# A change to a kernel

A Trainium2 kernel in raw Bass. Each change is traced through the code before it is run; then its result is given, and at the end why.

## The inputs

The reference program's inputs, by name, type and shape:

~~~text
x: float32 [50000, 96]
src: int32 [50000]
dst: int32 [50000]
edge_attr_4: float32 [50000, 4]
L1_gnn_W_node: float32 [96, 96]
L1_gnn_b_node: float32 [96]
L1_gnn_g_node: float32 [96]
L1_gnn_beta_node: float32 [96]
L1_gnn_W_edge: float32 [4, 96]
L1_gnn_b_edge: float32 [96]
L1_gnn_g_edge: float32 [96]
L1_gnn_beta_edge: float32 [96]
L1_gnn_W_msg: float32 [288, 96]
L1_gnn_b_msg: float32 [96]
L1_gnn_g_msg: float32 [96]
L1_gnn_beta_msg: float32 [96]
~~~

## The kernel

This version passes the check below. Parts that the changes do not touch are left out, as marked.

~~~python
import concourse.bass as bass
from concourse import mybir
from contextlib import ExitStack
F32 = mybir.dt.float32
I32 = mybir.dt.int32
ALU = mybir.AluOpType
ACT = mybir.ActivationFunctionType
AXX = mybir.AxisListType.X
P = 128
N = 50000
E = 50000
C = 96
ED = 4
EPS = 1e-5
W = 4
NODE_GROUPS = 98
NWIN = W * NODE_GROUPS
NPAD = NWIN * P
FULL_WIN = N // P
REST = N - FULL_WIN * P
T = 8
EDGE_GROUPS = 50
EPAD = EDGE_GROUPS * T * P
PAD_DST = NPAD
DUMP = NPAD + 1
TABLE_ROWS = NPAD + 1 + P
R = 15
ROW_GROUPS = FULL_WIN // R
CHUNK = E // (2 * EDGE_GROUPS)
NCHUNK = 2 * EDGE_GROUPS
SLOTS = 2
WP_E = 96
ROW = C + 2
HI, LO = 13, 32
A1 = C + 1
NACC = 2
# ... lines 37 to 43 left out
def wait(engine, sem, value):
    if not (isinstance(value, int) and value <= 0):
        engine.wait_ge(sem, value)
def is_last(i, n):
    return isinstance(i, int) and i == n - 1
def program(nc, x, src_g, dst_g, dst_row, dst_line, ea_t, ea_g, valid, w_node, b_node, g_node, beta_node, w_edge, b_edge,
            g_edge, beta_edge, w_msg, b_msg, g_msg, beta_msg, out):
    h1_tab = nc.dram_tensor("h1_tab", [N, C], F32, kind="Internal").ap()
    p_tab = nc.dram_tensor("p_tab", [NPAD, C], F32, kind="Internal").ap()
    q_tab = nc.dram_tensor("q_tab", [NPAD + 1, C], F32, kind="Internal").ap()
    sums = [nc.dram_tensor(f"sums{a}", [TABLE_ROWS, A1], F32, kind="Internal").ap() for a in range(NACC)]
    edge_rows = nc.dram_tensor("edge_rows", [EPAD, ROW], F32, kind="Internal").ap()
    src_p = nc.dram_tensor("src_p", [P, EDGE_GROUPS * T], I32, kind="Internal").ap()
    dst_q = nc.dram_tensor("dst_q", [P, EDGE_GROUPS * T], I32, kind="Internal").ap()
    msgs = [nc.dram_tensor(f"msgs{a}", [TABLE_ROWS, C], F32, kind="Internal").ap() for a in range(NACC)]
    whole = ExitStack()
    with whole:
        def keep(name, shape, dt=F32):
            return whole.enter_context(nc.sbuf_tensor(name, shape, dt))
        x1 = keep("x1", [P, NWIN * C])
        ident = keep("ident", [P, P])
        ones = keep("ones", [P, P])
        earlier = keep("earlier", [P, P])
        eps = keep("eps", [P, 1])
        dump_row = keep("dump_row", [P, 1])
        w_cat = keep("w_cat", [A1, 3 * C])
# ... lines 70 to 74 left out
        rows4 = keep("rows4", [P, 4 * C])
        kept = keep("kept", [P, NODE_GROUPS, 3 * W])
        grams = keep("grams", [C, 2, A1])
        starts = keep("starts", [1, 416], I32)
        flag = keep("flag", [1, 1], I32)
        line = keep("line", [P, P])
        v = Shared()
        v.edge_rows, v.src_p, v.dst_q, v.dst_line = edge_rows, src_p, dst_q, dst_line
        v.starts, v.flag, v.line, v.ea_g = starts, flag, line, ea_g
        v.x, v.src_g, v.dst_g, v.dst_row = x, src_g, dst_g, dst_row
        v.ea_t, v.valid, v.w_node, v.b_node = ea_t, valid, w_node, b_node
        v.g_node, v.beta_node, v.w_edge, v.b_edge = g_node, beta_node, w_edge, b_edge
        v.g_edge, v.beta_edge, v.w_msg, v.b_msg = g_edge, beta_edge, w_msg, b_msg
        v.g_msg, v.beta_msg, v.out, v.h1_tab = g_msg, beta_msg, out, h1_tab
        v.p_tab, v.q_tab, v.sums, v.msgs = p_tab, q_tab, sums, msgs
        v.x1, v.ident, v.ones, v.earlier = x1, ident, ones, earlier
        v.eps, v.dump_row, v.w_cat, v.w_ef = eps, dump_row, w_cat, w_ef
        v.w_e, v.be, v.ge, v.bte = w_e, be, ge, bte
        v.gn, v.btn, v.gm, v.btm = gn, btn, gm, btm
# ... lines 94 to 101 stand in the diff
    edges(nc, v, second=True)
    norm_rows_phase(nc, v)
    nodes(nc, v, last=True)
def setup_phase(nc, v):
    H = 2
    STEPS = ROW_GROUPS // H
    span = R * C
    main = FULL_WIN * P
    with ExitStack() as st:
        def sb(name, shape, dt=F32):
            return st.enter_context(nc.sbuf_tensor(name, shape, dt))
        def sem(name):
# ... lines 114 to 120 stand in the diff
        ids, consts = sem("ids"), sem("consts")
        weights, weights2 = sem("weights"), sem("weights2")
        x_in = [sem(f"x_in{u}") for u in range(H)]
        h_out = [sem(f"h_out{u}") for u in range(H)]
# ... lines 125 to 131 stand in the diff
        steps = STEPS
        with nc.Block() as block:
            @block.sync
            def _(sp):
                for dst, s in ((v.w_cat[0:C, 0:C], v.w_msg[0:C, :]), (v.w_cat[0:C, C:2 * C], v.w_msg[C:2 * C, :]),
                               (v.w_cat[0:C, 2 * C:], v.w_node[:, :]), (v.w_ef[:, :], v.w_msg[2 * C:3 * C, :]),
                               (v.w_e[:, :], v.w_edge[:, :]), (v.w_cat[C:A1, 2 * C:], v.b_node.rearrange("(a n) -> a n", a=1)),
                               (v.be, v.b_edge.rearrange("(n a) -> n a", a=1)), (v.ge, v.g_edge.rearrange("(n a) -> n a", a=1)),
# ... lines 140 to 143 left out
                    sp.dma_start(dst, s).then_inc(weights, 16)
                def step(i):
                    for u in range(H):
                        g = H * i + u
                        wait(sp, x_free, g - H + 1)
                        sp.dma_start(xin[:, u, :], xv[:, bass.ds(g * span, span)]).then_inc(x_in[u], 16)
                loop(sp, steps, step)
                sp.wait_ge(x_free, ROW_GROUPS)
                sp.dma_start(xin[0:REST, 0, 0:C], v.x[main:N, :]).then_inc(rest_in, 16)
            @block.gpsimd
            def _(pool):
                pool.memset(v.ident[:, :], 0.0).then_inc(ids, 1)
# ... lines 156 to 185 stand in the diff
                    last = dve.bn_stats(bn[0:rows, u, r, :], xi[0:rows, r * C:(r + 1) * C])
                last.then_inc(chain, 1)
                m = [mom[0:rows, k, 0:nrow] for k in range(8)]
                me, se, mo, so = (bn[0:rows, u, 0:nrow, k] for k in (1, 2, 4, 5))
                wait(dve, chain, 5 * g + 1)
                dve.tensor_tensor(m[0], me, mo, ALU.add)
                dve.tensor_tensor(m[1], me, mo, ALU.subtract)
                dve.tensor_tensor(m[2], se, so, ALU.add).then_inc(chain, 1)
                wait(dve, chain, 5 * g + 2)
                dve.scalar_tensor_tensor(m[3], m[1], 0.25, m[1], ALU.mult, ALU.mult).then_inc(chain, 1)
                wait(dve, chain, 5 * g + 3)
                dve.scalar_tensor_tensor(m[4], m[2], 1.0 / C, m[3], ALU.mult, ALU.add).then_inc(var_ready, 1)
                wait(dve, std_ready, g + 1)
                dve.reciprocal(m[6], m[5]).then_inc(chain, 1)
                wait(dve, chain, 5 * g + 4)
                dve.scalar_tensor_tensor(m[7], m[0], -0.5, m[6], ALU.mult, ALU.mult).then_inc(chain, 1)
                wait(dve, chain, 5 * g + 5)
                wait(dve, h_out[u], 16 * stores)
                for r in range(nrow):
                    last = dve.tensor_scalar(xo[0:rows, r * C:(r + 1) * C], xi[0:rows, r * C:(r + 1) * C],
                                             m[6][:, r:r + 1], m[7][:, r:r + 1], ALU.mult, ALU.add)
                last.then_inc(x_free, 1)
            @block.vector
            def _(dve):
                dve.memset(v.w_cat[C:A1, 0:C], 0.0).then_inc(pads, 1)
                dve.memset(pad_row, -1e30).then_inc(pads, 1)
                def step(i):
                    for u in range(H):
                        norm(dve, P, R, xin[:, u, :], xout[:, u, :], u, H * i + u, x_in[u], 16 * (i + 1), i)
                loop(dve, steps, step)
                norm(dve, REST, 1, xin[:, 0, :], xout[:, 0, :], 0, ROW_GROUPS, rest_in, 16, STEPS)
            @block.scalar
            def _(act):
# ... lines 219 to 225 stand in the diff
                                   bias=v.eps[0:rows, :]).then_inc(std_ready, 1)
                def step(i):
                    for u in range(H):
                        g = H * i + u
                        root(P, R, g)
                        wait(act, x_free, g + 1)
                        act.activation(xout[:, u, :], xout[:, u, :], ACT.Relu).then_inc(h_ready, 1)
                        wait(act, h_ready, g + 1)
                        act.dma_start(hv[:, bass.ds(g * span, span)], xout[:, u, :]).then_inc(h_out[u], 16)
                loop(act, steps, step)
                root(REST, 1, ROW_GROUPS)
                act.wait_ge(x_free, ROW_GROUPS + 1)
                act.activation(xout[0:REST, 0, 0:C], xout[0:REST, 0, 0:C], ACT.Relu).then_inc(h_ready, 1)
                act.wait_ge(h_ready, ROW_GROUPS + 1)
                act.dma_start(v.h1_tab[main:N, :], xout[0:REST, 0, 0:C]).then_inc(rest_out, 16)
# ... lines 241 to 246 stand in the diff
        def sem(name):
            return st.enter_context(nc.semaphore(name + "p"))
        def part(dt, lo, n, rows=P):
            t = v.x1[0:rows, lo:lo + n]
            return t if dt == F32 else t.bitcast(dt)
        dg, sg, da, db = (part(I32, k * NT, NT) for k in range(4))
        hi, lo, t0, t1, t2, t3 = (part(I32, (4 + k) * NT, NT) for k in range(6))
        hif, lof, up = (part(F32, (10 + k) * NT, NT) for k in range(3))
# ... lines 255 to 257 left out
        base = 14 * NT + NT * (HI + LO) // 2
# ... lines 259 to 261 left out
        cnt, incl, one, sc = part(F32, o, 416, 1), part(F32, o + 416, 416, 1), part(F32, o + 832, 416, 1), part(F32, o + 1248, 8, 1)
# ... lines 263 to 265 left out
        loaded, chain, hot, crossed, moved, summed, stored = (sem(n) for n in ("loaded", "chain", "hot", "crossed", "moved", "summed", "stored"))
        with nc.Block() as block:
            @block.sync
            def _(sp):
                sp.dma_start(dg, v.dst_g).then_inc(loaded, 16)
                sp.dma_start(sg, v.src_g).then_inc(loaded, 16)
                sp.dma_start(da, v.dst_line[:, 0:EPAD].rearrange("a (p c) -> (a p) c", p=P)).then_inc(loaded, 16)
                sp.dma_start(db, v.dst_line[:, 1:EPAD + 1].rearrange("a (p c) -> (a p) c", p=P)).then_inc(loaded, 16)
                sp.wait_ge(crossed, 1)
                for k in range(T):
                    sp.dma_start(blocks[:, k * HI * LO:(k + 1) * HI * LO],
                                 cross[k * HI:(k + 1) * HI, k * LO:(k + 1) * LO]).then_inc(moved, 16)
                sp.wait_ge(stored, 32)
            @block.scalar
            def _(act):
                act.wait_ge(chain, 12)
                act.dma_start(v.src_p, t0).then_inc(stored, 16)
                act.dma_start(v.dst_q, t3).then_inc(stored, 16)
                act.wait_ge(stored, 32)
            @block.vector
            def _(dve):
# ... lines 287 to 330 left out
                def step(i):
                    m = pe.matmul(ps[0:T * HI, 0:T * LO], oh_hi[:, bass.ds(i * T * HI, T * HI)],
                                  oh_lo[:, bass.ds(i * T * LO, T * LO)], start=isinstance(i, int) and i == 0,
                                  stop=is_last(i, EDGE_GROUPS), skip_group_check=True)
                    if is_last(i, EDGE_GROUPS):
                        m.then_inc(summed, 1)
# ... lines 337 to 341 left out
        def sem(name):
            return st.enter_context(nc.semaphore(name + "e"))
# ... lines 344 to 399 left out
class Messages:
    def __init__(self, nc, v, st, got, gotq, msg, gathered, msg_free):
        def sb(name, shape):
            return st.enter_context(nc.sbuf_tensor(name + "m", shape, F32))
        def sem(name):
            return st.enter_context(nc.semaphore(name + "m"))
        def bank(name, n=1):
            return st.enter_context(nc.psum_tensor(name + "m", [P, n * 512], F32))
# ... lines 408 to 411 left out
        self.ps_ef, self.ps_msg, self.ps_gram = bank("ps_ef", self.HB), bank("ps_msg", self.HB), bank("ps_gram")
        self.ea_in, self.ef_mm, self.ef_relu, self.msg_mm, self.with_p, self.with_q, self.ready, self.gram_done, self.ones, self.out = (
            sem(n) for n in ("ea_in", "ef_mm", "ef_relu", "msg_mm", "with_p", "with_q", "ready", "gram_done", "ones", "out"))
# ... lines 415 to 433 left out
    def gram(self, pe, i, u, k):
        first = isinstance(i, int) and i == 0 and u == 0 and k == 0
        end = is_last(i, EDGE_GROUPS // 2) and u == 1 and k == T - 1
        m = pe.matmul(self.ps_gram[0:C, 0:A1], self.msg(u, k, 0, C), self.msg(u, k, 0, A1), start=first, stop=end,
                      skip_group_check=True)
        if k == T - 1:
            m.then_inc(self.gram_done, 1)
    def edge_relu(self, act, g):
        HB = self.HB
        for h in range(HB):
            wait(act, self.ef_mm, HB * g + h + 1)
            wait(act, self.msg_mm, HB * (g - 1) + h + 1)
            act.activation(self.ef[:, h * 512:h * 512 + 512], self.ps_ef[0:C, h * 512:h * 512 + 512], ACT.Relu,
                           bias=self.v.be).then_inc(self.ef_relu, 1)
# ... lines 448 to 457 left out
    def message_relu(self, act, g, u):
        for h in range(self.HB):
            wait(act, self.with_q, self.HB * g + h + 1)
            self.msg_free(act, g)
            act.activation(self.msg(u, slice(4 * h, 4 * h + 4), 0, C), self.got[:, u, 4 * h:4 * h + 4, 0:C],
                           ACT.Relu).then_inc(self.ready, 1)
    def finish_dve(self, dve):
        dve.wait_ge(self.gram_done, EDGE_GROUPS)
        dve.tensor_copy(self.v.grams[:, 1, :], self.ps_gram[0:C, 0:A1]).then_inc(self.out, 1)
        dve.wait_ge(self.out, 1)
def gather_phase(nc, v, second):
    H = 2
    STEPS = EDGE_GROUPS // H
    tag = "g2" if second else "g1"
    with ExitStack() as st:
        def sb(name, shape, dt=F32):
            return st.enter_context(nc.sbuf_tensor(name + tag, shape, dt))
        def sem(name):
            return st.enter_context(nc.semaphore(name + tag))
        idx = [sb("src", [P, H, T], I32), sb("row", [P, H, T], I32)]
        dst = sb("dst", [P, H, T], I32)
        got = sb("got", [P, H, T, C if second else ROW])
        gotq = sb("gotq", [P, H, T, C]) if second else None
        rows = sb("rows", [P, H, T, ROW]) if second else got
        idx_in = [sem(f"idx_in{u}") for u in range(H)]
        gathered = [sem(f"gathered{u}") for u in range(H)]
        stored = [sem(f"stored{u}") for u in range(H)]
        dst_set, turn, ready = sem("dst_set"), sem("turn"), sem("ready")
        tables = [v.p_tab, v.q_tab] if second else [v.h1_tab]
        indices = [v.src_p, v.dst_q] if second else [v.src_g]
        NI = len(tables)
        def msg(u, k, c0, c1):
            return rows[:, u, k, c0:c1]
        if second:
            m = Messages(nc, v, st, got, gotq, msg, gathered, lambda act, g: wait(act, m.gram_done, g - 1))
        else:
            es = EdgeStats(nc, v, st, 0)
        with nc.Block() as block:
            @block.sync
            def _(sp):
                def loads(i, u):
                    wait(sp, gathered[u], 16 * NI * T * i)
                    wait(sp, dst_set, 2 * i + u - 1)
                    g = 2 * i + u
                    for ix, src in zip(idx, indices):
                        sp.dma_start(ix[:, u, :], src[:, bass.ds(g * T, T)]).then_inc(idx_in[u], 16)
                    sp.dma_start(dst[:, u, :], v.dst_g[:, bass.ds(g * T, T)]).then_inc(idx_in[u], 16)
                    if second:
                        m.load(sp, g)
                    else:
                        es.load(sp, i, u)
                def store(i, u):
                    g = 2 * i + u
                    if second:
                        wait(sp, m.ready, m.HB * (g + 1))
                    else:
                        wait(sp, gathered[u], 16 * T * (i + 1))
                    wait(sp, dst_set, g + 1)
                    sp.dma_start(v.edge_rows[bass.ds(g * T * P, T * P), :].rearrange("(p k) c -> p (k c)", p=P),
                                 rows[:, u, :, :].rearrange("p k c -> p (k c)")).then_inc(stored[u], 16)
                loads(0, 0)
                def step(i):
                    loads(i, 1)
                    store(i, 0)
                    if not is_last(i, STEPS):
                        loads(i + 1, 0)
                    store(i, 1)
                loop(sp, STEPS, step)
                if not second:
                    es.finish_sp(sp)
                for u in range(H):
                    sp.wait_ge(stored[u], 16 * STEPS)
            @block.gpsimd
            def _(pool):
                def step(i):
                    for u in range(H):
                        wait(pool, idx_in[u], 16 * (NI + 1) * (i + 1))
                        if second:
                            wait(pool, m.ready, m.HB * (2 * i + u - 1))
# ... lines 537 to 546 left out
            def _(dve):
                for u in range(H):
                    dve.memset(rows[:, u, :, C:A1], 1.0).then_inc(ready, 1)
                def step(i):
                    for u in range(H):
                        wait(dve, idx_in[u], 16 * (NI + 1) * (i + 1))
                        wait(dve, stored[u], 16 * i)
                        dve.tensor_copy(rows[:, u, :, A1], dst[:, u, :]).then_inc(dst_set, 1)
                        if second:
                            m.add_parts(dve, i, u)
                        else:
                            es.take(dve, i, u)
# ... lines 559 to 580 left out
                def step(i):
                    for u in range(H):
                        if second:
                            m.edge_relu(act, 2 * i + u)
                            wait(act, stored[u], 16 * i)
                            m.message_relu(act, 2 * i + u, u)
                        else:
                            es.relus(act, i, u)
# ... lines 589 to 592 left out
    H = 2
    STEPS = EDGE_GROUPS // H
# ... lines 595 to 599 left out
        def sb(name, shape, dt=F32):
            return st.enter_context(nc.sbuf_tensor(name + tag, shape, dt))
        def sem(name):
            return st.enter_context(nc.semaphore(name + tag))
        def bank(name, n=1):
            return st.enter_context(nc.psum_tensor(name + tag, [P, n * 512], F32))
        src, dst, rows = (sb(n, [P, H, T], I32) for n in ("src", "dst", "rows"))
# ... lines 607 to 615 left out
            tot = sb("tot", [P, H, T, C])
# ... lines 617 to 631 left out
        totals, copied, turn, ready = (sem(n) for n in ("totals", "copied", "turn", "ready"))
# ... lines 633 to 688 left out
                def step(i):
                    gather(i, 1)
                    scatter(i, 0)
                    if not is_last(i, STEPS):
                        gather(i + 1, 0)
                    scatter(i, 1)
# ... lines 695 to 775 left out
                def step(i):
                    for u in range(H):
                        if second:
                            m.edge_relu(act, H * i + u)
                            m.message_relu(act, H * i + u, u)
                        else:
                            es.relus(act, i, u)
# ... lines 783 to 785 left out
def scattered_node_phase(nc, v, last):
    H = 2
    STEPS = NODE_GROUPS // H
# ... lines 789 to 791 left out
    WP = W * P
    with ExitStack() as st:
        def sb(name, shape, dt=F32):
            return st.enter_context(nc.sbuf_tensor(name + tag, shape, dt))
        def sem(name):
            return st.enter_context(nc.semaphore(name + tag))
        def bank(name, n=1):
            return st.enter_context(nc.psum_tensor(name + tag, [P, n * 512], F32))
        xs = sb("xs", [P, H, W, C])
        sa, sb_ = sb("sa", [P, H, W, width]), sb("sb", [P, H, W, width])
        xn = sb("xn", [P, H, W, C])
        ht = sb("ht", [A1, H, WP])
        ps_t, ps_o = bank("ps_t", H), bank("ps_o", H if last else W)
        mine = sb("mine", [P, H, 3 * W])
        y = sb("y", [P, H, W, C if last else A1])
        if last:
            fin = sb("fin", [P, H, W, C])
        else:
            pq = sb("pq", [P, H, W, 2 * C])
            bn, mom = sb("bn", [P, H, W, 6]), sb("mom", [P, H, 8, W])
# ... lines 812 to 817 left out
        stored = [sem(f"stored{u}") for u in range(H)]
        xw = v.x[0:FULL_WIN * P, :].rearrange("(w p) f -> p w f", p=P)
# ... lines 820 to 824 left out
        with nc.Block() as block:
# ... lines 826 to 946 left out
            def _(pe):
                if not last:
                    pe.wait_ge(ready, H)
                def step(i):
                    for u in range(H):
# ... lines 952 to 965 left out
                        else:
# ... lines 967 to 972 left out
                            for w in range(W):
                                first = isinstance(i, int) and i == 0 and u == 0 and w == 0
                                end = is_last(i, STEPS) and u == H - 1 and w == W - 1
                                m = pe.matmul(ps_gram[0:C, 0:A1], y[:, u, w, 0:C], y[:, u, w, :], start=first, stop=end,
                                              skip_group_check=True)
# ... lines 978 to 980 left out
            def _(act):
                def step(i):
                    for u in range(H):
# ... lines 984 to 991 left out
                        if last:
# ... lines 993 to 996 left out
                            if is_last(i, STEPS) and u == H - 1:
                                k = FULL_WIN - W * g
                                act.dma_start(v.out[W * g * P:FULL_WIN * P, :].rearrange("(w p) f -> p w f", p=P),
                                              fin[:, u, 0:k, :]).then_inc(stored[u], 16)
                                act.dma_start(v.out[FULL_WIN * P:N, :], fin[0:REST, u, k, :]).then_inc(stored[u], 16)
                            else:
                                act.dma_start(v.out[bass.ds(g * WP, WP), :].rearrange("(w p) f -> p w f", p=P),
                                              fin[:, u, :, :]).then_inc(stored[u], 16)
                        else:
                            o = ps_o[:, :].rearrange("p (w c) -> p w c", w=W)
                            wait(act, stored[u], 32 * i)
                            act.activation(pq[:, u, :, :], o[:, :, 0:2 * C], ACT.Copy).then_inc(pq_ready, 1)
                            wait(act, gram_done, g - 1)
                            act.activation(y[:, u, :, 0:C], o[:, :, 2 * C:3 * C], ACT.Relu).then_inc(y_ready, 1)
                            wait(act, pq_ready, g + 1)
                            for t, part in ((v.p_tab, pq[:, u, :, 0:C]), (v.q_tab, pq[:, u, :, C:2 * C])):
                                act.dma_start(t[bass.ds(g * WP, WP), :].rearrange("(p w) f -> p w f", w=W), part
                                              ).then_inc(stored[u], 16)
# ... lines 1015 to 1020 stand in the diff
        scrap = st.enter_context(nc.sbuf_tensor("scrap_n", [C, C], F32))
        ps = st.enter_context(nc.psum_tensor("ps_rows", [P, 512], F32))
        chain, std_ready, diag_ready, rows_mm = (st.enter_context(nc.semaphore(n)) for n in ("chain_n", "std_n", "diag_n", "rows_n"))
        s = v.small
        with nc.Block() as block:
            @block.vector
            def _(dve):
                n = [0]
# ... lines 1029 to 1051 left out
            def _(act):
                for l in range(2):
                    act.wait_ge(chain, 8 * l + 4)
                    act.activation(s[:, 9 * l + 4:9 * l + 5], s[:, 9 * l + 3:9 * l + 4], ACT.Sqrt, bias=v.eps[0:C, :]).then_inc(std_ready, 1)
            @block.tensor
            def _(pe):
                pe.wait_ge(diag_ready, 4)
                pe.matmul(ps[:, 0:4 * C], v.ones[0:C, :], diag[:, :, :].rearrange("p k c -> p (k c)"),
                          start=True, stop=True).then_inc(rows_mm, 1)
# ... lines 1061 to 1070 left out
    valid = np.zeros((1, NPAD), np.float32)
# ... lines 1072 to 1091 left out
~~~

## The check

Each version is built for the chip and then run in the instruction-level simulator with its race detector on. The run must end, and the outputs must be finite and agree with the reference within bounds. A version can fail by a data race, a semaphore race, a deadlock, NaN or inf, wrong values, a read of memory that it has not written, or a refusal by the build. The simulator fills memory that was never written with NaN and refuses most reads of bytes that still belong to an earlier tile.

## Change 1, to the kernel above

~~~diff
--- before.py
+++ after.py
@@ -94,8 +94,10 @@
         v.small, v.rows4, v.kept, v.grams = small, rows4, kept, grams
         setup_phase(nc, v)
         plan_phase(nc, v)
-        layers(nc, v, fast=False)
+        layers(nc, v, fast=True)
 def layers(nc, v, fast):
+    if not fast:
+        zero_phase(nc, v)
     edges, nodes = (gather_phase, sorted_node_phase) if fast else (scatter_phase, scattered_node_phase)
     edges(nc, v, second=False)
     nodes(nc, v, last=False)
@@ -114,7 +116,6 @@
             return st.enter_context(nc.semaphore(name))
         xin = v.x1[:, 0:H * span].rearrange("p (u c) -> p u c", u=H)
         xout = v.x1[:, H * span:2 * H * span].rearrange("p (u c) -> p u c", u=H)
-        zero = v.x1[:, 2 * H * span:2 * H * span + 32 * A1]
         pad_row = v.x1[0:1, 17000:17000 + C]
         bn = sb("bn", [P, H, R, 6])
         mom = sb("mom", [P, 8, R])
@@ -125,7 +126,7 @@
         chain, var_ready, std_ready, xn_ready, h_ready = (sem(n) for n in ("chain", "var_ready", "std_ready", "xn_ready", "h_ready"))
         x_free = sem("x_free")
         pads = sem("pads")
-        zeroed = sem("zeroed")
+        padded = sem("padded")
         rest_in, rest_out = sem("rest_in"), sem("rest_out")
         xv = v.x[0:main, :].rearrange("(p t) f -> p (t f)", p=P)
         hv = v.h1_tab[0:main, :].rearrange("(p t) f -> p (t f)", p=P)
@@ -156,30 +157,19 @@
                 pool.memset(v.earlier[:, :], 1.0).then_inc(ids, 1)
                 pool.memset(v.ones[:, :], 1.0).then_inc(ids, 1)
                 pool.memset(v.eps[:, :], EPS).then_inc(ids, 1)
-                pool.memset(zero, 0.0).then_inc(ids, 1)
                 pool.iota(v.dump_row[:, :], [[0, 1]], base=DUMP, channel_multiplier=1,
                           allow_small_or_imprecise_dtypes=True).then_inc(ids, 1)
                 pool.iota(v.line[:, :], [[1, P]], base=0, channel_multiplier=0,
                           allow_small_or_imprecise_dtypes=True).then_inc(ids, 1)
-                pool.wait_ge(ids, 7)
+                pool.wait_ge(ids, 6)
                 pool.affine_select(out=v.ident[:, :], in_=v.ident[:, :], compare_op=ALU.not_equal, fill=1.0,
                                    base=0, pattern=[[-1, P]], channel_multiplier=1).then_inc(consts, 1)
                 pool.affine_select(out=v.earlier[:, :], in_=v.earlier[:, :], compare_op=ALU.is_gt, fill=0.0,
                                    base=0, pattern=[[-1, P]], channel_multiplier=1).then_inc(consts, 1)
                 pool.wait_ge(consts, 2)
-                n_zero = 0
-                for tab, wdt in [(s, A1) for s in v.sums] + [(m, C) for m in v.msgs]:
-                    rows = TABLE_ROWS // P
-                    for r0 in range(0, rows, 32):
-                        r1 = min(r0 + 32, rows)
-                        pool.dma_start(tab[r0 * P:r1 * P, :].rearrange("(p r) f -> p (r f)", p=P),
-                                       zero[:, 0:(r1 - r0) * wdt]).then_inc(zeroed, 16)
-                        n_zero += 1
-                    pool.dma_start(tab[rows * P:TABLE_ROWS, :], zero[0:TABLE_ROWS - rows * P, 0:wdt]).then_inc(zeroed, 16)
-                    n_zero += 1
                 pool.wait_ge(pads, 2)
-                pool.dma_start(v.q_tab[PAD_DST:PAD_DST + 1, :], pad_row).then_inc(zeroed, 16)
-                pool.wait_ge(zeroed, 16 * (n_zero + 1))
+                pool.dma_start(v.q_tab[PAD_DST:PAD_DST + 1, :], pad_row).then_inc(padded, 16)
+                pool.wait_ge(padded, 16)
             def norm(dve, rows, nrow, xi, xo, u, g, loaded, loads, stores):
                 wait(dve, loaded, loads)
                 for r in range(nrow):
@@ -219,7 +209,7 @@
                 act.dma_start(v.rows4[0:1, C:2 * C], v.b_msg.rearrange("(a n) -> a n", a=1)).then_inc(weights2, 16)
                 act.wait_ge(weights, 16 * 14)
                 act.wait_ge(weights2, 16)
-                act.wait_ge(ids, 7)
+                act.wait_ge(ids, 6)
                 def root(rows, nrow, g):
                     wait(act, var_ready, g + 1)
                     act.activation(mom[0:rows, 5, 0:nrow], mom[0:rows, 4, 0:nrow], ACT.Sqrt,
@@ -241,6 +231,28 @@
                 for u in range(H):
                     act.wait_ge(h_out[u], 16 * steps)
                 act.wait_ge(rest_out, 16)
+def zero_phase(nc, v):
+    BR = 32
+    rows = TABLE_ROWS // P
+    zero = v.x1[:, 0:BR * A1]
+    with nc.semaphore("blank") as blank, nc.semaphore("zeroed") as zeroed:
+        with nc.Block() as block:
+            @block.vector
+            def _(dve):
+                dve.memset(zero, 0.0).then_inc(blank, 1)
+            @block.sync
+            def _(sp):
+                sp.wait_ge(blank, 1)
+                n = 0
+                for tab, wdt in [(s, A1) for s in v.sums] + [(m, C) for m in v.msgs]:
+                    for r0 in range(0, rows, BR):
+                        r1 = min(r0 + BR, rows)
+                        sp.dma_start(tab[r0 * P:r1 * P, :].rearrange("(p r) f -> p (r f)", p=P),
+                                     zero[:, 0:(r1 - r0) * wdt]).then_inc(zeroed, 16)
+                        n += 1
+                    sp.dma_start(tab[rows * P:TABLE_ROWS, :], zero[0:TABLE_ROWS - rows * P, 0:wdt]).then_inc(zeroed, 16)
+                    n += 1
+                sp.wait_ge(zeroed, 16 * n)
 def plan_phase(nc, v):
     NT = EDGE_GROUPS * T
     with ExitStack() as st:
@@ -1015,6 +1027,365 @@
                 loop(act, STEPS, step)
                 act.wait_ge(stored[0], (1 if last else 2) * 16 * STEPS)
                 act.wait_ge(stored[1], (16 * STEPS + 16) if last else 32 * STEPS)
+def sorted_node_phase(nc, v, last):
+    H = 2
+    STEPS = NODE_GROUPS // H
+    tag = "sd" if last else "sc"
+    WP = W * P
+    RS = W * SLOTS
+    with ExitStack() as st:
+        def sb(name, shape, dt=F32):
+            return st.enter_context(nc.sbuf_tensor(name + tag, shape, dt))
+        def sem(name):
+            return st.enter_context(nc.semaphore(name + tag))
+        def bank(name, n=1):
+            return st.enter_context(nc.psum_tensor(name + tag, [P, n * 512], F32))
+        er = sb("er", [WP_E, H, W, SLOTS * ROW])
+        base = sb("base", [WP_E, RS])
+        rel = sb("rel", [WP_E, H, RS])
+        hot = sb("hot", [WP_E, H, RS, P])
+        xn = sb("xn", [P, H, W, C])
+        ht = sb("ht", [A1, H, WP])
+        mine = sb("mine", [P, H, 3 * W])
+        y = sb("y", [P, H, W, C if last else A1])
+        ps_agg, ps_t = bank("ps_agg", H), bank("ps_t")
+        if last:
+            tot = sb("tot", [P, H, W, C])
+            fin = sb("fin", [P, H, W, C])
+            ps_o = bank("ps_o", 1)
+        else:
+            xs = sb("xs", [P, H, W, C])
+            pq = sb("pq", [P, H, W, 2 * C])
+            bn, mom = sb("bn", [P, H, W, 6]), sb("mom", [P, H, 8, W])
+            ps_o = bank("ps_o", W)
+            ps_gram = bank("ps_gram")
+        names = ("base_set", "rel_ready", "hot_ready", "agg_mm", "deg_chain", "x1_ready", "stats_chain", "var_ready",
+                 "std_ready", "rstd_ready", "scaled", "xn_ready", "t_mm", "ht_ready", "o_mm", "pq_ready", "y_ready",
+                 "gram_done", "kept_it", "took", "agg_used", "tot_chain", "tot_ready", "pool_chain", "y_scaled",
+                 "fin_ready", "turn", "act_turn", "sp_turn", "ready")
+        (base_set, rel_ready, hot_ready, agg_mm, deg_chain, x1_ready, stats_chain, var_ready, std_ready, rstd_ready,
+         scaled, xn_ready, t_mm, ht_ready, o_mm, pq_ready, y_ready, gram_done, kept_it, took, agg_used, tot_chain,
+         tot_ready, pool_chain, y_scaled, fin_ready, turn, act_turn, sp_turn, ready) = (sem(n) for n in names)
+        rows_in = [sem(f"rows_in{u}") for u in range(H)]
+        x_in = [sem(f"x_in{u}") for u in range(H)]
+        stored = [sem(f"stored{u}") for u in range(H)]
+        xw = v.x[0:FULL_WIN * P, :].rearrange("(w p) f -> p w f", p=P)
+        K_END = FULL_WIN - W * (NODE_GROUPS - 1)
+        def at(i, u, d):
+            return i + (u + d) // H, (u + d) % H
+        def pipe(engine, body):
+            body(0)
+            body(1)
+            with engine.Fori(2, STEPS - 1) as i:
+                body(i)
+            body(STEPS - 1)
+        def is_first(i, u):
+            return isinstance(i, int) and i == 0 and u == 0
+        def is_end(i, u):
+            return is_last(i, STEPS) and u == H - 1
+        def before(i, u):
+            return None if is_first(i, u) else at(i, u, -1)
+        def after(i, u, d=1):
+            a = at(i, u, d)
+            return None if isinstance(a[0], int) and a[0] >= STEPS else a
+        with nc.Block() as block:
+            @block.sync
+            def _(sp):
+                def load_rows(i, u):
+                    g = H * i + u
+                    _, first_rows = nc.values_load_multi_w_load_instructions(
+                        v.starts[0:1, bass.ds(W * g, W)], engines=(sp.engine,), min_val=0, max_val=E,
+                        skip_runtime_bounds_check_because="sums of counts of E edges are at most E")
+                    wait(sp, agg_mm, g - 1)
+                    sp.sem_inc(sp_turn, 1)
+                    for w in range(W):
+                        sp.dma_start(er[:, u, w, :], v.edge_rows[bass.ds(first_rows[w], WP_E * SLOTS), :]
+                                     .rearrange("(p r) c -> p (r c)", p=WP_E)).then_inc(rows_in[u], 16)
+                def load_x(i, u):
+                    g = H * i + u
+                    wait(sp, kept_it, g - 1)
+                    wait(sp, xn_ready, g - 1)
+                    if is_end(i, u):
+                        k = K_END
+                        sp.dma_start(xs[:, u, 0:k, :], xw[:, FULL_WIN - k:FULL_WIN, :]).then_inc(x_in[u], 16)
+                        sp.dma_start(xs[0:REST, u, k, :], v.x[FULL_WIN * P:N, :]).then_inc(x_in[u], 16)
+                        nothing = v.valid[0:1, N:N + C]
+                        sp.dma_start(xs[REST:P, u, k, :], nothing.to_broadcast([P - REST, C])).then_inc(x_in[u], 16)
+                        sp.dma_start(xs[:, u, k + 1, :], nothing.to_broadcast([P, C])).then_inc(x_in[u], 16)
+                        assert k + 2 == W
+                        wait(sp, o_mm, g - 1)
+                        sp.dma_start(ht[C:A1, u, :], v.valid[:, g * WP:(g + 1) * WP]).then_inc(x_in[u], 16)
+                    else:
+                        sp.dma_start(xs[:, u, :, :], xw[:, bass.ds(W * g, W), :]).then_inc(x_in[u], 16)
+                def store(i, u):
+                    g = H * i + u
+                    if last:
+                        wait(sp, fin_ready, g + 1)
+                        if is_end(i, u):
+                            k = K_END
+                            sp.dma_start(v.out[W * g * P:FULL_WIN * P, :].rearrange("(w p) f -> p w f", p=P),
+                                         fin[:, u, 0:k, :]).then_inc(stored[u], 16)
+                            sp.dma_start(v.out[FULL_WIN * P:N, :], fin[0:REST, u, k, :]).then_inc(stored[u], 16)
+                        else:
+                            sp.dma_start(v.out[bass.ds(g * WP, WP), :].rearrange("(w p) f -> p w f", p=P),
+                                         fin[:, u, :, :]).then_inc(stored[u], 16)
+                    else:
+                        wait(sp, pq_ready, g + 1)
+                        for t, c0 in ((v.p_tab, 0), (v.q_tab, W * C)):
+                            sp.dma_start(t[bass.ds(g * WP, WP), :].rearrange("(p w) f -> p (w f)", w=W),
+                                         pq[:, u, :, :].rearrange("p w c -> p (w c)")[:, c0:c0 + W * C]).then_inc(stored[u], 16)
+                load_rows(0, 0)
+                load_rows(0, 1)
+                if not last:
+                    load_x(0, 0)
+                def step(i):
+                    for u in range(H):
+                        if after(i, u, 2):
+                            load_rows(*after(i, u, 2))
+                        if after(i, u) and not last:
+                            load_x(*after(i, u))
+                        if before(i, u):
+                            store(*before(i, u))
+                pipe(sp, step)
+                store(STEPS - 1, H - 1)
+                for u in range(H):
+                    sp.wait_ge(stored[u], (16 * STEPS + 16 * u) if last else 32 * STEPS)
+            @block.gpsimd
+            def _(pool):
+                def take_factors(i, u):
+                    g = H * i + u
+                    wait(pool, xn_ready, g - 1)
+                    pool.sem_inc(turn, 1)
+                    pool.tensor_copy(mine[:, u, :], v.kept[:, bass.ds(g, 1), :].rearrange("p a c -> p (a c)")).then_inc(took, 1)
+                def node_part(i, u):
+                    g = H * i + u
+                    a_node, c_node = (v.rows4[:, k * C:(k + 1) * C].unsqueeze(1).to_broadcast([P, W, C]) for k in (0, 1))
+                    wait(pool, y_ready, g + 1)
+                    pool.tensor_tensor(y[:, u, :, :], y[:, u, :, :], a_node, ALU.mult).then_inc(pool_chain, 1)
+                    wait(pool, pool_chain, 2 * g + 1)
+                    pool.tensor_tensor(y[:, u, :, :], y[:, u, :, :], c_node, ALU.add).then_inc(pool_chain, 1)
+                    wait(pool, pool_chain, 2 * g + 2)
+                    pool.sem_inc(turn, 1)
+                    pool.tensor_tensor(y[:, u, :, :].rearrange("p w c -> p (w c)"), y[:, u, :, :].rearrange("p w c -> p (w c)"),
+                                       v.x1[:, bass.ds(g * W * C, W * C)], ALU.add).then_inc(y_scaled, 1)
+                if last:
+                    take_factors(0, 0)
+                def step(i):
+                    for u in range(H):
+                        g = H * i + u
+                        if last:
+                            if after(i, u):
+                                take_factors(*after(i, u))
+                            if before(i, u):
+                                node_part(*before(i, u))
+                        else:
+                            wait(pool, x1_ready, g + 1)
+                            wait(pool, scaled, g + 1)
+                            pool.sem_inc(turn, 1)
+                            pool.tensor_copy(v.x1[:, bass.ds(g * W * C, W * C)], xs[:, u, :, :].rearrange("p w c -> p (w c)"))
+                            pool.tensor_copy(v.kept[:, bass.ds(g, 1), :].rearrange("p a c -> p (a c)"), mine[:, u, :]).then_inc(kept_it, 1)
+                pipe(pool, step)
+                if last:
+                    node_part(STEPS - 1, H - 1)
+            @block.vector
+            def _(dve):
+                for r in range(SLOTS):
+                    for w in range(W):
+                        dve.memset(base[:, w * SLOTS + r:w * SLOTS + r + 1], float(w * P))
+                if not last:
+                    for u in range(H):
+                        dve.memset(ht[C:A1, u, :], 1.0)
+                        dve.memset(y[:, u, :, C:A1], 1.0)
+                dve.sem_inc(ready, 1)
+                dve.drain().then_inc(base_set, 1)
+                def one_hot(i, u):
+                    g = H * i + u
+                    wait(dve, rows_in[u], 16 * W * (i + 1))
+                    wait(dve, base_set, g + 1)
+                    dst = er[:, u, :, :].rearrange("p w (r c) -> p (w r) c", r=SLOTS)[:, :, A1]
+                    dve.tensor_tensor(rel[:, u, :], dst, base[:, :], ALU.subtract).then_inc(rel_ready, 1)
+                    wait(dve, rel_ready, g + 1)
+                    wait(dve, agg_mm, g - 1)
+                    dve.tensor_scalar(base[:, :], base[:, :], float(WP), None, ALU.add).then_inc(base_set, 1)
+                    dve.tensor_tensor(hot[:, u, :, :], rel[:, u, :].unsqueeze(2).to_broadcast([WP_E, RS, P]),
+                                      v.line[0:WP_E, :].unsqueeze(1).to_broadcast([WP_E, RS, P]), ALU.is_equal).then_inc(hot_ready, 1)
+                def sums(u):
+                    return ps_agg[:, u * 512:u * 512 + W * A1].rearrange("p (w c) -> p w c", w=W)
+                def make_x1(i, u):
+                    g = H * i + u
+                    m = [mom[:, u, k, :] for k in range(8)]
+                    agg = sums(u)
+                    wait(dve, agg_mm, g + 1)
+                    wait(dve, kept_it, g - 1)
+                    dve.tensor_copy(mine[:, u, 2 * W:], agg[:, :, C])
+                    dve.tensor_scalar(m[0], agg[:, :, C], 1.0, None, ALU.max).then_inc(deg_chain, 1)
+                    wait(dve, deg_chain, 2 * g + 1)
+                    dve.reciprocal(m[1], m[0]).then_inc(deg_chain, 1)
+                    wait(dve, deg_chain, 2 * g + 2)
+                    wait(dve, x_in[u], 16 * STEPS + 4 * 16 if is_end(i, u) else 16 * (i + 1))
+                    for w in range(W):
+                        op = dve.scalar_tensor_tensor(xs[:, u, w, :], agg[:, w, 0:C], m[1][:, w:w + 1], xs[:, u, w, :],
+                                                      ALU.mult, ALU.add)
+                    op.then_inc(x1_ready, 1)
+                    wait(dve, x1_ready, g + 1)
+                    for w in range(W):
+                        op = dve.bn_stats(bn[:, u, w, :], xs[:, u, w, :])
+                    op.then_inc(stats_chain, 1)
+                    wait(dve, stats_chain, 3 * g + 1)
+                    me, se, mo, so = (bn[:, u, :, k] for k in (1, 2, 4, 5))
+                    dve.tensor_tensor(m[2], me, mo, ALU.add)
+                    dve.tensor_tensor(m[3], me, mo, ALU.subtract)
+                    dve.tensor_tensor(m[4], se, so, ALU.add).then_inc(stats_chain, 1)
+                    wait(dve, stats_chain, 3 * g + 2)
+                    dve.scalar_tensor_tensor(m[5], m[3], 0.25, m[3], ALU.mult, ALU.mult).then_inc(stats_chain, 1)
+                    wait(dve, stats_chain, 3 * g + 3)
+                    dve.scalar_tensor_tensor(m[6], m[4], 1.0 / C, m[5], ALU.mult, ALU.add).then_inc(var_ready, 1)
+                def factors(i, u):
+                    g = H * i + u
+                    wait(dve, std_ready, g + 1)
+                    dve.reciprocal(mine[:, u, 0:W], mom[:, u, 7, :]).then_inc(rstd_ready, 1)
+                    wait(dve, rstd_ready, g + 1)
+                    dve.scalar_tensor_tensor(mine[:, u, W:2 * W], mom[:, u, 2, :], -0.5, mine[:, u, 0:W], ALU.mult, ALU.mult
+                                             ).then_inc(scaled, 1)
+                def message_part(i, u):
+                    g = H * i + u
+                    a_msg, c_msg = (v.rows4[:, k * C:(k + 1) * C] for k in (2, 3))
+                    agg = sums(u)
+                    wait(dve, agg_mm, g + 1)
+                    wait(dve, fin_ready, g - 1)
+                    dve.tensor_tensor(tot[:, u, :, :], agg[:, :, 0:C], a_msg.unsqueeze(1).to_broadcast([P, W, C]),
+                                      ALU.mult).then_inc(tot_chain, 1)
+                    wait(dve, tot_chain, g + 1)
+                    for w in range(W):
+                        op = dve.scalar_tensor_tensor(tot[:, u, w, :], c_msg, agg[:, w, C:A1], tot[:, u, w, :], ALU.mult, ALU.add)
+                    op.then_inc(agg_used, 1)
+                def finish(i, u):
+                    g = H * i + u
+                    wait(dve, agg_used, g + 1)
+                    wait(dve, stored[u], 16 * i)
+                    wait(dve, y_scaled, g + 1)
+                    dve.tensor_tensor(fin[:, u, :, :], tot[:, u, :, :], y[:, u, :, :], ALU.add).then_inc(fin_ready, 1)
+                one_hot(0, 0)
+                def step(i):
+                    for u in range(H):
+                        if last:
+                            message_part(i, u)
+                            if after(i, u):
+                                one_hot(*after(i, u))
+                            if before(i, u):
+                                finish(*before(i, u))
+                        else:
+                            make_x1(i, u)
+                            if after(i, u):
+                                one_hot(*after(i, u))
+                            factors(i, u)
+                pipe(dve, step)
+                if last:
+                    finish(STEPS - 1, H - 1)
+                else:
+                    dve.wait_ge(gram_done, NODE_GROUPS)
+                    dve.tensor_copy(v.grams[:, 0, :], ps_gram[0:C, 0:A1]).then_inc(ready, 1)
+                    dve.wait_ge(ready, 2)
+            @block.tensor
+            def _(pe):
+                pe.wait_ge(base_set, 1)
+                def aggregate(i, u):
+                    g = H * i + u
+                    wait(pe, hot_ready, g + 1)
+                    wait(pe, agg_used if last else x1_ready, g - 1)
+                    for w in range(W):
+                        for r in range(SLOTS):
+                            m = pe.matmul(ps_agg[:, u * 512 + w * A1:u * 512 + (w + 1) * A1], hot[:, u, w * SLOTS + r, :],
+                                          er[:, u, w, r * ROW:r * ROW + A1], start=r == 0, stop=r == SLOTS - 1)
+                    m.then_inc(agg_mm, 1)
+                def turn_rows(i, u):
+                    g = H * i + u
+                    wait(pe, xn_ready, g + 1)
+                    wait(pe, ht_ready, g)
+                    for w in range(W):
+                        m = pe.transpose(ps_t[0:C, w * P:(w + 1) * P], xn[:, u, w, :], v.ident[:, :])
+                    m.then_inc(t_mm, 1)
+                def products(i, u):
+                    g = H * i + u
+                    wait(pe, ht_ready, g + 1)
+                    wait(pe, y_ready, g)
+                    if is_end(i, u) and not last:
+                        wait(pe, x_in[u], 16 * STEPS + 4 * 16)
+                    for w in range(W):
+                        if last:
+                            m = pe.matmul(ps_o[:, w * C:(w + 1) * C], ht[:, u, w * P:(w + 1) * P], v.w_cat[:, 2 * C:],
+                                          start=True, stop=True)
+                        else:
+                            m = pe.matmul(ps_o[:, w * 512:w * 512 + 3 * C], ht[:, u, w * P:(w + 1) * P], v.w_cat[:, :],
+                                          start=True, stop=True)
+                    m.then_inc(o_mm, 1)
+                def gram(i, u):
+                    g = H * i + u
+                    wait(pe, y_ready, g + 1)
+                    for w in range(W):
+                        m = pe.matmul(ps_gram[0:C, 0:A1], y[:, u, w, 0:C], y[:, u, w, :], start=is_first(i, u) and w == 0,
+                                      stop=is_end(i, u) and w == W - 1, skip_group_check=True)
+                    m.then_inc(gram_done, 1)
+                aggregate(0, 0)
+                def step(i):
+                    for u in range(H):
+                        if before(i, u):
+                            products(*before(i, u))
+                        if after(i, u):
+                            aggregate(*after(i, u))
+                        turn_rows(i, u)
+                        if before(i, u) and not last:
+                            gram(*before(i, u))
+                pipe(pe, step)
+                products(STEPS - 1, H - 1)
+                if not last:
+                    gram(STEPS - 1, H - 1)
+            @block.scalar
+            def _(act):
+                def norm(i, u):
+                    g = H * i + u
+                    if last:
+                        wait(act, took, g + 1)
+                    else:
+                        wait(act, scaled, g + 1)
+                    wait(act, t_mm, g - 1)
+                    if last:
+                        act.sem_inc(act_turn, 1)
+                    for w in range(W):
+                        rows = v.x1[:, bass.ds(g * W * C + w * C, C)] if last else xs[:, u, w, :]
+                        op = act.activation(xn[:, u, w, :], rows, ACT.Identity, scale=mine[:, u, w:w + 1],
+                                            bias=mine[:, u, W + w:W + w + 1])
+                    op.then_inc(xn_ready, 1)
+                def outputs(i, u):
+                    g = H * i + u
+                    wait(act, o_mm, g + 1)
+                    if last:
+                        wait(act, fin_ready, g - 1)
+                        act.activation(y[:, u, :, :], ps_o[:, 0:W * C].rearrange("p (w c) -> p w c", w=W), ACT.Relu).then_inc(y_ready, 1)
+                    else:
+                        o = ps_o[:, :].rearrange("p (w c) -> p w c", w=W)
+                        wait(act, stored[u], 32 * i)
+                        pq_ = pq[:, u, :, :].rearrange("p w c -> p (w c)").rearrange("p (t w c) -> p w t c", t=2, w=W)
+                        act.activation(pq_, o[:, :, 0:2 * C].rearrange("p w (t c) -> p w t c", t=2), ACT.Copy).then_inc(pq_ready, 1)
+                        wait(act, gram_done, g - 1)
+                        act.activation(y[:, u, :, 0:C], o[:, :, 2 * C:3 * C], ACT.Relu).then_inc(y_ready, 1)
+                def turned(i, u):
+                    g = H * i + u
+                    wait(act, t_mm, g + 1)
+                    wait(act, o_mm, g - 1)
+                    act.activation(ht[0:C, u, :], ps_t[0:C, :], ACT.Relu).then_inc(ht_ready, 1)
+                def step(i):
+                    for u in range(H):
+                        if not last:
+                            g = H * i + u
+                            wait(act, var_ready, g + 1)
+                            act.activation(mom[:, u, 7, :], mom[:, u, 6, :], ACT.Sqrt, bias=v.eps[:, :]).then_inc(std_ready, 1)
+                        norm(i, u)
+                        if before(i, u):
+                            outputs(*before(i, u))
+                        turned(i, u)
+                pipe(act, step)
+                outputs(STEPS - 1, H - 1)
 def norm_rows_phase(nc, v):
     with ExitStack() as st:
         diag = st.enter_context(nc.sbuf_tensor("diag", [C, 4, C], F32))
~~~

### Trace

1. Hunks in order.
   - `layers(nc, v, fast=True)` selects `gather_phase` and `sorted_node_phase`; `zero_phase` is called only when not fast.
   - Setup loses `zero`, its memset and its DMAs. `ids` goes from 7 to 6, and `zeroed` becomes `padded` for the one `pad_row` DMA.
   - `act.wait_ge(ids, 7)` becomes 6.
   - `zero_phase` is new: x1 scratch, semaphores `blank` and `zeroed`.
   - `sorted_node_phase` is new: SBUF tiles `er`, `base`, `rel`, `hot`, `xn`, `ht`, `mine`, `y` and others; PSUM `ps_agg`, `ps_t`, `ps_o`, `ps_gram`; 36 semaphores; five engine programs.

2. Setup counts. The remaining increments of `ids` are the memsets of ident, earlier, ones and eps plus two iotas, which is 6. Both waits now ask for 6. `padded` gets one DMA of 16 and a wait for 16. The removed block also filled `sums` and `msgs`; does the fast path read them? The new phase reads `v.edge_rows`, `v.x`, `v.valid`, `v.starts`, `v.kept` and `v.x1`. The printed gather lines use `h1_tab`, `p_tab`, `q_tab` and `edge_rows`. Nothing printed on that path reads `sums` or `msgs`.

3. Space. PSUM when not last: 2 + 1 + 4 + 1 = 8 banks, exactly the 8 available; when last: 2 + 1 + 1 = 4. SBUF per partition for the first call: er 6272, hot 8192, xn 3072, ht 4096, y 3104, xs 3072, pq 6144 and under 1 KiB of small tiles, about 34.6 KB. The kept tensors hold 150528 for x1 and roughly 13 KB more. The sum, about 198 KB, is well below about 212,800.

4. Row loads. `first_rows[w]` is at most 50000, and 96 * 2 = 192 rows follow, ending by 50192, inside EPAD = 51200. The starts index reaches 4 * 97 + 4 = 392 of 416. `rows_in[u]` receives 64 per trip and the DVE waits for `16 * W * (i + 1)`. Can the next trip's increments meet that wait early? Group g+2 is loaded only after `agg_mm` reaches g+1, which needs `hot_ready` for g, which follows the DVE's wait. That closes it.

5. Aggregation. `rel` subtracts w*128 + 512*g; `hot` compares with 0..127; a row of another window yields zeros. Each PSUM group w takes columns w*97 to w*97+97, ending at 388 of 512. `start=r == 0` clears the bank's bits, but group w-1 is complete by then and its data stay, as the Trainium skill's PSUM page states (bits are cleared, not data). Slot reuse: `aggregate` waits for `x1_ready` or `agg_used` at g-1, after the slot's last reader.
   Whether the edges are sorted and every window holds at most 192 of them is not shown by the printed lines.

6. First call, pipeline. For middle group g:
   - SP: rows g+2 need `agg_mm` g+1; x for g+1 needs `kept_it` and `xn_ready` at g; store g-1 needs `pq_ready` g.
   - DVE: make_x1(g), one_hot(g+1), factors(g).
   - PE: products(g-1), aggregate(g+1), turn_rows(g), gram(g-1).
   - ACT: sqrt(g), norm(g), outputs(g-1), turned(g).

   Is there a cycle? one_hot(g+1) uses rows loaded in SP step g-1, aggregate(g+1) follows it, and norm(g) needs factors(g), which needs only the ACT sqrt at the start of ACT's step. outputs(g-1) needs products(g-1), which needs turned(g-1) from the previous ACT step. No wait points forward. PSUM: `ps_t` is rewritten after `ht_ready` g, and `ps_o` after `y_ready` g-1, which follows the `pq` read on the same ACT queue.

7. End of the first call. K_END = 390 - 388 = 2. Load (48,1) issues five DMAs, so `x_in[1]` is 16*48 + 80 = 848, equal to 16*49 + 64 = 848. The `ht[C:A1, 1, :]` DMA waits for `o_mm` 96, and products(97) waits for 848. `ready` gets 1 from `sem_inc` and 1 from the grams copy, and the wait is for 2.

8. Initial contents of `ht`, by call. The matmul in `products` when last is `pe.matmul(ps_o[:, w * C:(w + 1) * C], ht[:, u, w * P:(w + 1) * P], v.w_cat[:, 2 * C:], ...)`. `ht` has A1 = 97 partitions, so partition 96 is read; it multiplies the `b_node` row of `w_cat`. Who writes partition 96?
   - `turned` writes `ht[0:C, u, :]`, partitions 0 to 95 only.
   - `dve.memset(ht[C:A1, u, :], 1.0)` stands under `if not last:`.
   - The DMA `sp.dma_start(ht[C:A1, u, :], v.valid...)` is inside `load_x`, and both calls carry `not last`.

   With last=True no instruction writes it.

9. Could the first call's ones survive? `ht` is a new tensor each time, named `htsc` and then `htsd`, released when the first ExitStack closes. Its offset in the phase is about 6272 + 32 + 64 + 8192 + 3072 = 17632 in both calls, if the allocator is a plain stack. Between the calls the second `gather_phase` allocates idx, dst, `got` 6144, `gotq` 6144 and `rows` 6272, so `rows` spans about 12480 to 18752 and covers part of that range, with the Messages tiles after it. The bytes are therefore another tile's leftovers or unwritten, never data of `htsd`. All the lines using this local `ht` are printed, so no left-out line can fill it.

10. When it is met. In the second call, PE runs aggregate(0), step(0) with no `before`, aggregate(1), turn_rows(0), and then products(0,0) at u = 1. It waits for `ht_ready` 1, which covers only partitions 0 to 95, and issues the matmul on 97 partitions. Nothing blocks before that: take_factors(0,0) needs nothing from this phase, norm(0) needs `took` 1, and t_mm and ht_ready follow.

11. Remaining places of the last call. `stored[1]` ends at 16*48 + 32 = 800, and the wait asks 16*49 + 16 = 800. `fin` and `tot` reuse is guarded by `stored[u]` and `fin_ready`; `y` reuse by `fin_ready` g-1. No other fault appears.

12. Weighing. The first node call looks ordered and balanced. On every schedule the second call's first product reads partition 96 of `htsd`, which nothing writes. The forecast is a refused read of unwritten or foreign bytes; were it not refused, the stale row times `b_node` would spoil the values or bring in NaN. The unsettled sortedness of the edges is only a possibility and ranks below.

Verdict before the run: it reads memory that it has not written, or goes out of bounds (chance of passing: 4 in 100).

### Result

The version read memory that it had not written, or went out of bounds.

~~~text
RuntimeError: Attempt to read data for sbuf tensor htsd (id: 56) accessed memory that's potentially conflicting with
  - rowsg2 (line 486, 
~~~

## Trying a fix

Steps 8 to 10 found this: `htsd` is the last call's `ht`, and partition 96 is never written. The conflict names `rowsg2`, the gather's `rows`, which step 9 placed there; 486 stands in its part, and the text is cut. The ones memset must run in both calls.

~~~diff
--- before.py
+++ after.py
@@ -1193,7 +1193,7 @@
                     for w in range(W):
                         dve.memset(base[:, w * SLOTS + r:w * SLOTS + r + 1], float(w * P))
-                if not last:
-                    for u in range(H):
-                        dve.memset(ht[C:A1, u, :], 1.0)
+                for u in range(H):
+                    dve.memset(ht[C:A1, u, :], 1.0)
+                    if not last:
                         dve.memset(y[:, u, :, C:A1], 1.0)
                 dve.sem_inc(ready, 1)
~~~

Both slots of partition 96 now hold ones before the `drain` raises `base_set`, and the tensor engine waits for that count before any product. `turned` leaves the partition alone, so the bias row enters every product. Padding nodes gain only values that `store` skips. No count or space total changes. The remaining risk is a second fault behind this one, in the end of the last call or in the edge order, which the printed lines do not show. Chance of passing: 87 in 100.

The patched version passed the check.

The run confirms that the unwritten partition was the only thing that stopped the check; the patched version was not run on a chip. The patch cures the fault: `dve.memset(ht[C:A1, u, :], 1.0)` runs in both calls, ahead of the `base_set` count on which the tensor engine waits. It gives up no overlap and no part of the change. Under `last`, `y` has no column C, so its memset rightly stays conditional.

## Why change 1 failed

A matmul reads every partition of its operand, so each call has to write the constant row of `ht` itself. The check's own rule decides the case: it refuses most reads of bytes that still belong to an earlier tile, this one among them. The message, as printed, does not name the reading instruction. Only the matmuls in `products` read `ht`, so it is one of them, and the first is the likely one. Before the change `scattered_node_phase` ran instead, whose writes to `ht` are left out; likely they filled that row.

A chip would be harmed (not run): stale row data would multiply `b_node` in the matmul, giving wrong outputs.

The trace in hindsight. The forecast of the trace was right. Step 8 decided it, by listing the writers of `ht` and the partition that none reaches when last. Step 9 named `rows` of the second gather as a possible earlier owner. Its offset assumed a plain stack allocator, a guess that the result supports only as far as the overlap. Step 1's "36 semaphores" holds: 30 names plus three pairs. Step 5's window limit and edge order were not shown by the printed lines; the patched version, with the same aggregation, settles them for the check's input. Step 11's count of 800 for `stored[1]` holds too.

To carry over. When one phase function serves two calls by a flag, list for each flag value who writes every partition of a tile read whole, above all the constant bias row.
